# A change to a kernel

A Trainium2 kernel in Tile. Each change is traced through the code before it is run; then its result is given, and at the end why.

## The inputs

From the reference program:

~~~python
kernel_name = 'mk_metaformer_d2_conv_nhwc96_c025c0'
~~~

The reference program's inputs, by name, type and shape:

~~~text
x: float32 [8, 128, 128, 96]
L0_conv_w1: float32 [192, 96]
L0_conv_soa1_scale: float32 [1]
L0_conv_soa1_bias: float32 [1]
L0_conv_cw0: float32 [16, 9, 192, 2]
L0_conv_cw1: float32 [8, 4, 192, 2]
L0_conv_cw2: float32 [24, 13, 192, 2]
L0_conv_sp_w: float32 [48, 96]
L0_conv_bn_gamma: float32 [48]
L0_conv_bn_beta: float32 [48]
L0_conv_bn_mean: float32 [48]
L0_conv_bn_var: float32 [48]
L0_conv_fc1: float32 [36, 144]
L0_conv_mlp_scale: float32 [1]
L0_conv_mlp_bias: float32 [1]
L0_conv_fc2: float32 [576, 36]
L0_conv_w2: float32 [96, 192]
L0_ffn_W1: float32 [384, 96]
L0_ffn_b1: float32 [384]
L0_ffn_W2: float32 [96, 384]
L0_ffn_b2: float32 [96]
L1_conv_W_in: float32 [384, 96]
L1_conv_conv_w: float32 [192, 1, 3, 3]
L1_conv_conv_b: float32 [192]
L1_conv_x_proj_weight: float32 [2, 38, 192]
L1_conv_dt_projs_weight: float32 [2, 192, 6]
L1_conv_dt_projs_bias: float32 [2, 192]
L1_conv_A_logs: float32 [384, 16]
L1_conv_Ds: float32 [384]
L1_conv_W_out: float32 [96, 192]
L1_ffn_W1: float32 [384, 96]
L1_ffn_b1: float32 [384]
L1_ffn_W2: float32 [96, 384]
L1_ffn_b2: float32 [96]
~~~

## The kernel

This version passes the check below. Parts that the changes do not touch are left out, as marked.

~~~python
from contextlib import ExitStack
import concourse.bass as bass
import concourse.tile as tile
from concourse import mybir
from concourse.bass import ds
from concourse.masks import make_identity
from concourse._compat import with_exitstack
F32 = mybir.dt.float32
F16 = mybir.dt.float16
BF16 = mybir.dt.bfloat16
F8 = mybir.dt.float8e5
AF = mybir.ActivationFunctionType
ALU = mybir.AluOpType
PSUM = bass.MemoryType.PSUM
DRAM = bass.MemoryType.DRAM
B, H, W, C = 8, 128, 128, 96
L = H * W
M = 192
NS = 3
CWH = (16, 8, 24)
CWW = (9, 4, 13)
SC, RH = 48, 36
KW = 65
FF = 384
NST = 16
NR = 6
TC = 1024
NCH = L // TC
HB = TC // W
# ... lines 30 to 36 stand in the diff
    v = ap.rearrange("(p o) -> p o", o=1)
    return v if p0 is None else v[p0:p1]
def row(ap, parts):
    n = ap.shape[0]
    return ap.rearrange("(o c) -> o c", o=1).to_broadcast([parts, n])
def layer_norm(nc, pool, x, out, eps, mhalf):
    st = pool.tile([128, TG, 6], F32, tag="ln_st", name="ln_st")
    mv = pool.tile([128, TG, 2], F32, tag="ln_mv", name="ln_mv")
    for j in range(TG):
        nc.vector.bn_stats(st[:, j, :], x[:, j, :])
        nc.vector.bn_aggr(mv[:, j, :], st[:, j, :])
    ve = pool.tile([128, TG], F32, tag="ln_ve", name="ln_ve")
    nc.vector.tensor_scalar(ve, mv[:, :, 1], eps, None, ALU.add)
    rs = pool.tile([128, TG], F32, tag="ln_rs", name="ln_rs")
    nc.gpsimd.tensor_tensor(rs, ve, mhalf, ALU.pow)
    for j in range(TG):
        nc.vector.tensor_scalar(
            out[:, j, :],
            x[:, j, :],
            mv[:, j, 0:1],
            rs[:, j : j + 1],
            ALU.subtract,
            ALU.mult,
            saturate=False,
        )
class Ffn:
    def __init__(self, nc, cpool, lpool, name, w1t, b1, w2t, b2, ident8, mhalf):
        self.nc, self.ident8, self.mhalf = nc, ident8, mhalf
        w1f = lpool.tile([C, FF], F32, name=f"{name}_w1f")
        nc.sync.dma_start(w1f, w1t)
        self.w1 = cpool.tile([C, FF], F8, name=f"{name}_w1")
        nc.vector.tensor_copy(self.w1, w1f, saturate=False)
# ... lines 69 to 79 left out
        nc.sync.dma_start(b2f, row(b2, 128))
        b28 = lpool.tile([128, C], F8, name=f"{name}_b28")
        nc.vector.tensor_copy(b28, b2f, saturate=False)
        self.b2 = cpool.tile([128, 1, C], F32, name=f"{name}_b2")
        nc.vector.tensor_copy(self.b2[:, 0, :], b28)
    def __call__(self, pool, psum, x, out, tags):
# ... lines 86 to 96 left out
        nc.scalar.activation(xt, pt, AF.Copy, saturate=False)
        hq = pool.tile([128, FF // 128, nt], F8, tag="ff_hq", name="ff_hq")
        for k in range(FF // 128):
            ph = psum.tile([128, nt], F32, tag=th, name="ff_ph")
            nc.tensor.matmul(ph, self.w1[:, k * 128 : (k + 1) * 128], xt, start=True, stop=True)
            h1 = pool.tile([128, nt], F16, tag="ff_h1", name="ff_h1")
            nc.scalar.copy(h1, ph)
            h2 = pool.tile([128, nt], F16, tag="ff_h2", name="ff_h2")
            nc.vector.tensor_scalar(h2, h1, self.b1[:, k : k + 1], 0.0, ALU.add, ALU.max)
            nc.vector.tensor_copy(hq[:, k, :], h2, saturate=False)
        py = psum.tile([128, TG, C], F32, tag=ty, name="ff_py")
# ... lines 108 to 117 left out
        nc.scalar.copy(y1, py)
        y2 = pool.tile([128, TG, C], F16, tag="ff_y2", name="ff_y2")
        nc.gpsimd.tensor_tensor(y2, y1, self.b2.to_broadcast([128, TG, C]), ALU.add)
        nc.gpsimd.tensor_tensor(out, x, y2, ALU.add)
def upsample_filters(tc, p, tall):
    nc = tc.nc
    with ExitStack() as ctx:
        one = ctx.enter_context(tc.tile_pool(name="up1", bufs=1))
        two = ctx.enter_context(tc.tile_pool(name="up2", bufs=3))
        psum = ctx.enter_context(tc.tile_pool(name="upp", bufs=4, space=PSUM))
# ... lines 128 to 131 left out
        for s, src in enumerate((p.cw0, p.cw1, p.cw2)):
            nc.sync.dma_start(cw[32 * s : 32 * s + CWW[s], 0 : CWH[s], :], src)
        cwv = cw.rearrange("p h (m c) -> p h m c", c=2)
        G = 3
        for g in range(M // G):
            ps = psum.tile([96, G, 2, KW], F32, tag="up", name="up")
            for i in range(G):
                for c in range(2):
                    for s in range(NS):
                        q = slice(32 * s, 32 * s + CWW[s])
# ... lines 142 to 149 left out
            nc.scalar.copy(t, ps.rearrange("p g c k -> p g (c k)"))
            nc.sync.dma_start(tall[:, g * G : (g + 1) * G, :], t)
def layer0(tc, p, tall, x2d, xcd, zsd):
    nc = tc.nc
    with ExitStack() as ctx:
        cp = ctx.enter_context(tc.tile_pool(name="l0c", bufs=1))
        wk = ctx.enter_context(tc.tile_pool(name="l0w", bufs=2))
        psum = ctx.enter_context(tc.tile_pool(name="l0p", bufs=2, space=PSUM))
        ident = cp.tile([128, 128], F32, name="ident")
        make_identity(nc, ident)
        ident8 = cp.tile([128, 128], F8, name="ident8")
        nc.vector.tensor_copy(ident8, ident, saturate=False)
        mhalf = cp.tile([128, TG], F32, name="mhalf")
        nc.vector.memset(mhalf, -0.5)
        def load(name, src, shape):
            t = cp.tile(shape, F32, name=name)
            nc.sync.dma_start(t, src)
            return t
        cos = load("cos", p.cos, [128, 128])
        sin = load("sin", p.sin, [128, 128])
        fw = load("fw", p.fw, [128, 2 * KW])
        iw = load("iw", p.iw, [128, 128])
        rht = load("rht", p.rht, [96, 128])
        w1 = load("w1", p.w1t, [C, M])
        w2 = load("w2", p.w2t.rearrange("(k p) c -> p k c", p=C), [C, 2, C])
        spw = load("spw", p.spt, [C, SC])
        fc1a = load("fc1a", p.fc1t[0:C, :], [C, RH])
        fc1b = load("fc1b", p.fc1t[C : C + SC, :], [SC, RH])
        fc2 = load("fc2", p.fc2t, [RH, NS * M])
        win = load("win", p.wint, [C, 4 * C])
        s1 = load("s1", row(p.soa1_scale, 128), [128, 1])
        s1b = load("s1b", row(p.soa1_bias, 128), [128, 1])
        ms = load("ms", row(p.mlp_scale, RH), [RH, 1])
        mb = load("mb", row(p.mlp_bias, RH), [RH, 1])
        gam = load("gam", col(p.bn_gamma), [SC, 1])
        bet = load("bet", col(p.bn_beta), [SC, 1])
        bmean = load("bmean", col(p.bn_mean), [SC, 1])
        bvar = load("bvar", col(p.bn_var), [SC, 1])
        bns = cp.tile([SC, 1], F32, name="bns")
        nc.vector.tensor_scalar(bns, bvar, 1e-5, None, ALU.add)
        nc.gpsimd.tensor_tensor(bns, bns, mhalf[:SC, 0:1], ALU.pow)
        nc.vector.tensor_tensor(bns, bns, gam, ALU.mult)
        bnb = cp.tile([SC, 1], F32, name="bnb")
        nc.vector.tensor_tensor(bnb, bmean, bns, ALU.mult)
        nc.vector.tensor_tensor(bnb, bet, bnb, ALU.subtract)
        with tc.tile_pool(name="l0f", bufs=1) as lp:
            ffn = Ffn(nc, cp, lp, "f0", p.f0_w1t, p.f0_b1, p.f0_w2t, p.f0_b2, ident8, mhalf)
        img = cp.tile([128, M, H], F32, name="img")
        gacc = cp.tile([C, NTG], F32, name="gacc")
        sacc = cp.tile([SC, NTG], F32, name="sacc")
        rsel = cp.tile([96, M, 1], F32, name="rsel")
        with tc.For_i(0, B, 1) as b:
            for g in range(NTG):
                xt = wk.tile([128, TG, C], F32, tag="x", name="xt", bufs=3)
                nc.sync.dma_start(
                    xt,
                    p.x[ds(b, 1), g * TG : (g + 1) * TG, :, :].rearrange("o h w c -> w (o h) c"),
# ... lines 207 to 210 left out
                for j in range(TG):
                    nc.tensor.transpose(pt[:, j * 128 : (j + 1) * 128], xn[:, j, :], ident)
                xnt = wk.tile([C, TG * 128], F32, tag="xnt", name="xnt")
                nc.scalar.activation(xnt, pt, AF.Copy, accum_out=gacc[:, g : g + 1])
                pp = psum.tile([SC, TG * 128], F32, tag="p2", name="pp")
                nc.tensor.matmul(pp, spw, xnt, start=True, stop=True)
                sj = wk.tile([SC, TG * 128], F32, tag="sj", name="sj")
                nc.scalar.activation(
                    sj, pp, AF.Relu, bias=bnb, scale=bns, accum_out=sacc[:, g : g + 1]
                )
                for jj in range(TG // 2):
                    px = psum.tile([128, 2, M], F32, tag="p1", name="px")
                    for j in range(2):
                        h = 2 * jj + j
                        nc.tensor.matmul(
                            px[:, j, :], xnt[:, h * 128 : (h + 1) * 128], w1, start=True, stop=True
                        )
                    r = wk.tile([128, 2, M], F32, tag="r", name="r")
                    nc.scalar.activation(r, px, AF.Relu)
                    q = wk.tile([128, 2, M], F32, tag="q", name="q")
                    nc.vector.scalar_tensor_tensor(q, r, s1, r, ALU.mult, ALU.mult)
                    h = g * TG + 2 * jj
                    nc.gpsimd.tensor_scalar(
                        img[:, :, h : h + 2].rearrange("p m h -> p h m"), q, s1b, None, ALU.add
# ... lines 235 to 237 left out
            gm = wk.tile([C, 1], F32, tag="gm", name="gm")
            nc.vector.tensor_scalar(gm, gs, 1.0 / L, None, ALU.mult)
# ... lines 240 to 242 left out
            nc.vector.tensor_scalar(sm, ss, 1.0 / L, None, ALU.mult)
            ph = psum.tile([RH, 1], F32, tag="p0", name="ph")
            nc.tensor.matmul(ph, fc1a, gm, start=True, stop=False)
# ... lines 246 to 249 left out
            nc.vector.scalar_tensor_tensor(h2, hr, ms, hr, ALU.mult, ALU.mult)
            hm = wk.tile([RH, 1], F32, tag="hm", name="hm")
            nc.vector.tensor_tensor(hm, h2, mb, ALU.add)
            hb = wk.tile([RH, 96], F32, tag="hb", name="hb")
            nc.vector.tensor_copy(hb, hm.to_broadcast([RH, 96]))
            lg = wk.tile([96, NS, M], F32, tag="lg", name="lg", bufs=1)
            for s in range(NS):
                pl = psum.tile([96, M], F32, tag="p1", name="pl")
                nc.tensor.matmul(pl, hb, fc2[:, s * M : (s + 1) * M], start=True, stop=True)
                nc.scalar.copy(lg[:, s, :], pl)
            mx = wk.tile([96, M], F32, tag="mx", name="mx", bufs=1)
            nc.vector.tensor_tensor(mx, lg[:, 0, :], lg[:, 1, :], ALU.max)
            nc.vector.tensor_tensor(mx, mx, lg[:, 2, :], ALU.max)
            for s in range(NS):
                nc.vector.tensor_tensor(lg[:, s, :], lg[:, s, :], mx, ALU.subtract)
            nc.scalar.activation(lg, lg, AF.Exp)
            sw = wk.tile([96, M], F32, tag="sw", name="sw", bufs=1)
            nc.vector.tensor_tensor(sw, lg[:, 0, :], lg[:, 1, :], ALU.add)
            nc.vector.tensor_tensor(sw, sw, lg[:, 2, :], ALU.add)
            nc.vector.reciprocal(sw, sw)
            for s in range(NS):
                q = slice(32 * s, 32 * s + 32)
                nc.vector.tensor_tensor(rsel[q, :, 0], lg[q, s, :], sw[q, :], ALU.mult)
            G = 3
            for g in range(M // G):
                m0 = g * G
                tm = wk.tile([96, G, 2 * KW], F32, tag="tm", name="tm", bufs=3)
                nc.sync.dma_start(tm, tall[:, m0 : m0 + G, :])
                tr = wk.tile([96, G, 2 * KW], F32, tag="tr", name="tr")
                nc.gpsimd.tensor_tensor(
                    tr, tm, rsel[:, m0 : m0 + G, :].to_broadcast([96, G, 2 * KW]), ALU.mult
# ... lines 281 to 284 left out
                nc.scalar.copy(cb.rearrange("p g c k -> p g (c k)"), pc)
# ... lines 286 to 289 left out
                nc.scalar.copy(sp[:, :, 0 : 2 * KW], pw)
                nc.vector.tensor_scalar(
                    sp[:, :, 2 * KW : 3 * KW], pw[:, :, 0:KW], -1.0, None, ALU.mult
# ... lines 293 to 298 left out
                nc.vector.tensor_tensor(
                    yr, pf, cb[:, :, 0:1, :].to_broadcast([128, G, 2, KW]), ALU.mult
                )
                yi = wk.tile([128, G, 2, KW], F32, tag="yi", name="yi")
                nc.vector.tensor_tensor(
                    yi, pf, cb[:, :, 1:2, :].to_broadcast([128, G, 2, KW]), ALU.mult
# ... lines 305 to 307 left out
                nc.gpsimd.tensor_tensor(la[:, :, 0:KW], yr[:, :, 0, :], yi[:, :, 1, :], ALU.subtract)
                nc.gpsimd.tensor_tensor(
                    la[:, :, KW:128], yr[:, :, 1, 1 : KW - 1], yi[:, :, 0, 1 : KW - 1], ALU.add
                )
                nc.vector.scalar_tensor_tensor(
                    lb[:, :, 0:KW], yr[:, :, 1, :], -1.0, yi[:, :, 0, :], ALU.mult, ALU.subtract
                )
                nc.scalar.copy(lb[:, :, KW:128], la[:, :, 1 : KW - 1])
# ... lines 316 to 319 left out
                nc.scalar.copy(img[:, m0 : m0 + G, :], pz)
            for g in range(NTG):
                xt = wk.tile([128, TG, C], F32, tag="x", name="xt", bufs=3)
                nc.sync.dma_start(
                    xt,
                    p.x[ds(b, 1), g * TG : (g + 1) * TG, :, :].rearrange("o h w c -> w (o h) c"),
                )
                xs = wk.tile([C, 2, TG * 128], F32, tag="xs", name="xs")
                for k in range(2):
# ... lines 329 to 339 left out
                    else:
                        nc.scalar.copy(xs[:, k, :], ps)
# ... lines 342 to 352 left out
                nc.vector.tensor_tensor(x1, xt, po, ALU.add)
                x2 = wk.tile([128, TG, C], F32, tag="x2", name="x2")
                ffn(wk, psum, x1, x2, ("p1", "p2", "p3"))
                nc.sync.dma_start(
                    x2d[ds(b, 1), g * TG : (g + 1) * TG, :, :].rearrange("o h w c -> w (o h) c"),
# ... lines 358 to 362 left out
                for j in range(TG):
                    nc.tensor.transpose(pt[:, j * 128 : (j + 1) * 128], xn[:, j, :], ident)
                xnt = wk.tile([C, TG * 128], F32, tag="xnt", name="xnt")
                nc.vector.tensor_copy(xnt, pt)
                xz = wk.tile([128, 3, TG, W], F32, tag="xz", name="xz")
                for k in range(3):
                    pi = psum.tile([128, TG, W], F32, tag="p2", name="pi")
# ... lines 370 to 378 left out
                    elif k == 1:
                        nc.vector.tensor_copy(xz[0:64, k], pi[0:64])
                        nc.scalar.activation(xz[64:128, k], pi[64:128], AF.Silu)
                    else:
                        nc.scalar.activation(xz[:, k], pi, AF.Silu)
                r0 = 1 + g * TG
                t0 = g * TG * W
                for src, lo, hi in ((xz[:, 0], 0, 128), (xz[0:64, 1], 128, M)):
                    nc.sync.dma_start(
                        xcd[ds(b, 1), lo:hi, r0 : r0 + TG, :].rearrange("o d h w -> d (o h) w"), src
                    )
                for src, lo, hi in ((xz[64:128, 1], 0, 64), (xz[:, 2], 64, M)):
                    nc.sync.dma_start(
                        zsd[ds(b, 1), lo:hi, t0 : t0 + TG * W].rearrange("o d t -> d (o t)"),
                        src.rearrange("d h w -> d (h w)"),
                    )
def tile_parts(bp, t):
    if t < 2:
        return [(slice(0, 128), 2 * bp + t, slice(0, 128))]
    return [(slice(64 * q, 64 * q + 64), 2 * bp + q, slice(128, M)) for q in range(2)]
def scan_layer(tc, p, xcd, zsd, ud, yfd, gd, dld, bcd):
    nc = tc.nc
    HALF = TC // 2
    NG = NST // 4
    NB = M // 32
    with ExitStack() as ctx:
        cp = ctx.enter_context(tc.tile_pool(name="scc", bufs=1))
        wk = ctx.enter_context(tc.tile_pool(name="scw", bufs=2))
        w1 = ctx.enter_context(tc.tile_pool(name="sc1", bufs=1))
        psa = ctx.enter_context(tc.tile_pool(name="scpa", bufs=2, space=PSUM))
        ps1 = ctx.enter_context(tc.tile_pool(name="scp1", bufs=1, space=PSUM))
        ident = cp.tile([128, 128], F32, name="ident")
        make_identity(nc, ident)
        selx = cp.tile([128, 4, 128], F32, name="selx")
        nc.sync.dma_start(selx, p.selx)
        sely = cp.tile([128, 32], F32, name="sely")
        nc.sync.dma_start(sely, p.sely)
        kinds = (
            [(slice(0, 128), slice(0, 128))],
            [(slice(0, 64), slice(128, M)), (slice(64, 128), slice(128, M))],
        )
        cwt = cp.tile([128, 2, 9], F32, name="cwt")
        cbt = cp.tile([128, 2], F32, name="cbt")
        dtb = cp.tile([128, 2, 2], F32, name="dtb")
        dsk = cp.tile([128, 2, 2], F32, name="dsk")
        for k, parts in enumerate(kinds):
            for q, c in parts:
                nc.sync.dma_start(cwt[q, k, :], p.conv_w[c, :])
                nc.sync.dma_start(cbt[q, k : k + 1], col(p.conv_b, c.start, c.stop))
                for d in range(2):
                    lo, hi = d * M + c.start, d * M + c.stop
                    nc.sync.dma_start(dtb[q, d, k : k + 1], col(p.dt_b, lo, hi))
                    nc.sync.dma_start(dsk[q, d, k : k + 1], col(p.ds, lo, hi))
        at = cp.tile([128, 2, NB, NG], F32, name="at")
        for i in range(4):
            for d in range(2):
                for kb in range(NB):
                    lo = d * M + 32 * kb
                    nc.sync.dma_start(
                        at[32 * i : 32 * i + 32, d, kb, :], p.a_logs[lo : lo + 32, i::4]
                    )
        nc.scalar.activation(at, at, AF.Exp)
        nc.vector.tensor_scalar(at, at, -1.0, None, ALU.mult)
        cdiag = cp.tile([128, 2, 9, 128], F32, name="cdiag")
        ddiag = cp.tile([128, 2, 128], F32, name="ddiag")
        dsum = cp.tile([128, 2], F32, name="dsum")
        nc.vector.tensor_tensor(dsum, dsk[:, 0, :], dsk[:, 1, :], ALU.add)
        for k in range(2):
            for j in range(9):
                nc.vector.tensor_scalar(
                    cdiag[:, k, j, :], ident, cwt[:, k, j : j + 1], None, ALU.mult
                )
            nc.vector.tensor_scalar(ddiag[:, k, :], ident, dsum[:, k : k + 1], None, ALU.mult)
# ... lines 452 to 458 stand in the diff
                for q, b, c in tile_parts(0, t):
                    for lo, n, at0 in (
                        (NR, NST, b * NST),
                        (NR + NST, NST, 2 * NST + b * NST),
# ... lines 463 to 652 stand in the diff
        cp = ctx.enter_context(tc.tile_pool(name="l1c", bufs=1))
        wk = ctx.enter_context(tc.tile_pool(name="l1w", bufs=3))
        psum = ctx.enter_context(tc.tile_pool(name="l1p", bufs=2, space=PSUM))
        ident8 = cp.tile([128, 128], F8, name="ident8")
        mhalf = cp.tile([128, TG], F32, name="mhalf")
        nc.vector.memset(mhalf, -0.5)
        with tc.tile_pool(name="l1f", bufs=1) as lp:
            ident = lp.tile([128, 128], F32, name="ident")
            make_identity(nc, ident)
            nc.vector.tensor_copy(ident8, ident, saturate=False)
            ffn = Ffn(nc, cp, lp, "f1", p.f1_w1t, p.f1_b1, p.f1_w2t, p.f1_b2, ident8, mhalf)
        wo0 = cp.tile([128, C], F32, name="wo0")
        nc.sync.dma_start(wo0, p.woutt[0:128, :])
        wo1 = cp.tile([64, C], F32, name="wo1")
        nc.sync.dma_start(wo1, p.woutt[128:M, :])
        with tc.For_i(0, B, 1) as b:
            for g in range(NTG):
                tok = slice(g * TG * W, (g + 1) * TG * W)
                g0 = wk.tile([128, TG * W], F32, tag="g0", name="g0")
                nc.sync.dma_start(g0, gd[ds(b, 1), 0:128, tok].rearrange("o d t -> d (o t)"))
                g1 = wk.tile([64, TG * W], F32, tag="g1", name="g1")
                nc.sync.dma_start(g1, gd[ds(b, 1), 128:M, tok].rearrange("o d t -> d (o t)"))
                x2 = wk.tile([128, TG, C], F32, tag="x2", name="x2")
                nc.sync.dma_start(
                    x2,
                    x2d[ds(b, 1), g * TG : (g + 1) * TG, :, :].rearrange("o h w c -> w (o h) c"),
                )
                po = psum.tile([128, TG, C], F32, tag="p0", name="po")
                for j in range(TG):
                    js = slice(j * 128, (j + 1) * 128)
                    nc.tensor.matmul(po[:, j, :], g0[:, js], wo0, start=True, stop=False)
                    nc.tensor.matmul(po[:, j, :], g1[:, js], wo1, start=False, stop=True)
                x3 = wk.tile([128, TG, C], F32, tag="x3", name="x3")
                nc.vector.tensor_tensor(x3, x2, po, ALU.add)
                y = wk.tile([128, TG, C], F32, tag="y", name="y")
                ffn(wk, psum, x3, y, ("p1", "p2", "p3"))
                nc.sync.dma_start(
                    out[ds(b, 1), g * TG : (g + 1) * TG, :, :].rearrange("o h w c -> w (o h) c"), y
                )
@with_exitstack
def kernel_body(ctx: ExitStack, tc: tile.TileContext, p: Params, out: bass.AP):
    nc = tc.nc
    dp = ctx.enter_context(tc.tile_pool(name="scratch", bufs=1, space=DRAM))
    tall = dp.tile([96, M, 2 * KW], F32, name="tall")
# ... lines 697 to 707 stand in the diff
        for b in range(B):
            for c in (slice(0, 128), slice(128, M)):
                n = c.stop - c.start
                nc.sync.dma_start(xcd[b, c, 0, :], z[:n, 0:W])
# ... lines 712 to 720 stand in the diff
    layer1_tail(tc, p, x2d, gd, out)
def _cubic(t, a=-0.75):
    t = abs(t)
    if t <= 1.0:
        return (a + 2) * t**3 - (a + 3) * t**2 + 1.0
    if t < 2.0:
        return a * t**3 - 5 * a * t**2 + 8 * a * t - 4 * a
    return 0.0
def _constants():
    import numpy as np
    def resize(old, new):
        r = np.zeros((new, old), np.float32)
        for j in range(new):
            s = j * (old - 1) / (new - 1)
            f = int(np.floor(s))
            for k in range(-1, 3):
                r[j, min(max(f + k, 0), old - 1)] += _cubic(s - (f + k))
        return r
    i = np.arange(128)
    cos = np.cos(2 * np.pi * (np.outer(i, i) % 128) / 128)
    sin = np.sin(2 * np.pi * (np.outer(i, i) % 128) / 128)
    fw = np.concatenate([cos[:, :KW], -sin[:, :KW]], 1) / 128
    k = np.full((KW, 1), 2.0)
    k[0] = k[KW - 1] = 1.0
    iw = np.concatenate([k * cos[:KW], -2 * sin[1 : KW - 1]], 0) / 128
    rht = np.zeros((96, H))
    rwt = np.zeros((96, KW))
    for s in range(NS):
        rht[32 * s : 32 * s + CWH[s]] = resize(CWH[s], H).T
        rwt[32 * s : 32 * s + CWW[s]] = resize(CWW[s], KW).T
    selx = np.zeros((128, 4, 128))
    sely = np.zeros((128, 32))
    for j in range(32):
        for i in range(4):
            sely[32 * i + j, j] = 1
            for r in range(4):
                selx[32 * r + j, r, 32 * i + j] = 1
    made = {"cos": cos, "sin": sin, "fw": fw, "iw": iw, "rht": rht, "rwt": rwt, "selx": selx, "sely": sely}
    return {n: np.ascontiguousarray(a, dtype=np.float32) for n, a in made.items()}
def kernel(**inputs):
# ... lines 761 to 764 left out
    given = {
# ... lines 766 to 787 left out
        "dtt": a["L1_conv_dt_projs_weight"].transpose(0, 2, 1),
        "dt_b": a["L1_conv_dt_projs_bias"].reshape(2 * M),
        "a_logs": a["L1_conv_A_logs"],
        "ds": a["L1_conv_Ds"],
# ... lines 792 to 802 left out
    arrays, p = {}, Params()
    for n, v in given.items():
        v = np.ascontiguousarray(v)
        arrays[f"in_{n}_dram"] = v
        t = nc.dram_tensor(f"in_{n}_dram", v.shape, mybir.dt.from_np(v.dtype), kind="ExternalInput")
        setattr(p, n, t.ap())
    out = nc.dram_tensor("out_0_dram", (B, H, W, C), F32, kind="ExternalOutput").ap()
# ... lines 810 to 813 left out
~~~

## The check

Each version is built for the chip and then run in the instruction-level simulator with its race detector on. The run must end, and the outputs must be finite and agree with the reference within bounds. A version can fail by a data race, a semaphore race, a deadlock, NaN or inf, wrong values, a read of memory that it has not written, or a refusal by the build. The simulator fills memory that was never written with NaN and refuses most reads of bytes that still belong to an earlier tile. Tile gives a tile its slot at its first write; tiles of one tag take their slots in the order in which the code first writes them, while other ready work may be reordered; a deadlock over slots is found when the kernel is built.

## Change 1, to the kernel above

~~~diff
--- before.py
+++ after.py
@@ -30,7 +30,6 @@
 TG = 4
 NTG = H // TG
 XROWS = H + 2 + HB
-UCH = NCH + 2
 class Params:
     pass
 def col(ap, p0=None, p1=None):
@@ -452,7 +451,7 @@
         NX = 4 * NST + 2 * NR
         xpw = cp.tile([128, 2, 3, NX], F32, name="xpw")
         nc.vector.memset(xpw, 0.0)
-        dtw = cp.tile([2 * NR, 2, 3, 128], F32, name="dtw")
+        dtw = cp.tile([NX, 2, 3, 128], F32, name="dtw")
         nc.vector.memset(dtw, 0.0)
         for d in range(2):
             for t in range(3):
@@ -463,190 +462,323 @@
                         (0, NR, 4 * NST + b * NR),
                     ):
                         nc.sync.dma_start(xpw[q, d, t, at0 : at0 + n], p.xpt[d, c, lo : lo + n])
-                    nc.sync.dma_start(dtw[b * NR : (b + 1) * NR, d, t, q], p.dtt[d, :, c])
-        sets = []
-        for s in range(2):
-            k = Params()
-            k.s = s
-            k.u = [cp.tile([128, TC], F32, name=f"u{s}{t}") for t in range(3)]
-            k.du = [cp.tile([128, TC], F32, name=f"du{s}{t}") for t in range(3)]
-            sets.append(k)
-        h0 = cp.tile([128, 12 * NG], F32, name="h0")
+                    lo = 4 * NST + b * NR
+                    nc.sync.dma_start(dtw[lo : lo + NR, d, t, q], p.dtt[d, :, c])
+        h0 = cp.tile([128, 2, 12 * NG], F32, name="h0")
         def halves():
             return [(i, slice(i * HALF, (i + 1) * HALF)) for i in range(2)]
         def kind(t):
             return 0 if t < 2 else 1
-        def prepare(bp, d, k, c):
-            if d == 0:
-                for t in range(3):
+        def conv_steps(plan, bp, c, at0, gap):
+            def load(t, st):
+                def f():
                     xin = wk.tile([128, HB + 2, W + 2], F32, tag="xin", name="xin")
                     nc.gpsimd.memset(xin[:, :, 0:1], 0.0)
                     nc.gpsimd.memset(xin[:, :, W + 1 : W + 2], 0.0)
-                    for q, b, ch in tile_parts(bp, t):
+                    for q, b, ch in tile_parts(0, t):
                         nc.sync.dma_start(
-                            xin[q, :, 1 : W + 1], xcd[b, ch, ds(c * HB, HB + 2), :]
+                            xin[q, :, 1 : W + 1],
+                            xcd[ds(bp * 2 + b, 1), ch, c * HB : c * HB + HB + 2, :].rearrange(
+                                "o d h w -> (o d) h w"
+                            ),
                         )
-                    for i, hs in halves():
-                        pv = ps1.tile([128, HB // 2, W], F32, tag="pp", name="pv")
-                        for j in range(9):
-                            r = i * (HB // 2) + j // 3
-                            nc.tensor.matmul(
-                                pv,
-                                cdiag[:, kind(t), j, :],
-                                xin[:, r : r + HB // 2, j % 3 : j % 3 + W],
-                                start=(j == 0),
-                                stop=(j == 8),
-                            )
-                        nc.scalar.activation(
-                            k.u[t][:, hs],
-                            pv.rearrange("p h w -> p (h w)"),
-                            AF.Identity,
-                            bias=cbt[:, kind(t) : kind(t) + 1],
+                    st["xin"] = xin
+                return f
+            def taps(t, st, i, js):
+                def f():
+                    if js[0] == 0:
+                        st["pv"] = ps1.tile([128, HB // 2, W], F32, tag="pp", name="pv")
+                    for j in js:
+                        r = i * (HB // 2) + j // 3
+                        nc.tensor.matmul(
+                            st["pv"],
+                            cdiag[:, kind(t), j, :],
+                            st["xin"][:, r : r + HB // 2, j % 3 : j % 3 + W],
+                            start=(j == 0),
+                            stop=(j == 8),
                         )
+                return f
+            def evict(t, st, i, hs):
+                def f():
+                    if i == 0:
+                        st["pre"] = wk.tile([128, TC], F32, tag="pre", name="pre")
+                    nc.scalar.activation(
+                        st["pre"][:, hs],
+                        st["pv"].rearrange("p h w -> p (h w)"),
+                        AF.Identity,
+                        bias=cbt[:, kind(t) : kind(t) + 1],
+                    )
+                return f
+            def silu(t, st):
+                def f():
+                    nc.scalar.activation(st["pre"], st["pre"], AF.Silu)
+                    nc.scalar.preload_act_table_set("natural_log_exp_and_others")
+                    nc.sync.dma_start(ud[t, :, c * TC : (c + 1) * TC], st["pre"])
+                return f
+            for t in range(3):
+                st = {}
+                at = at0 + 16 * gap * t
+                plan(at - 4 * gap, load(t, st))
+                for i, hs in halves():
+                    for n, js in enumerate(((0, 1), (2, 3), (4, 5), (6, 7), (8,))):
+                        plan(at + gap * (7 * i + n), taps(t, st, i, js))
+                    plan(at + gap * (7 * i + 5.5), evict(t, st, i, hs))
+                plan(at + gap * 14, silu(t, st))
+        def prepare_steps(plan, d, c, k, at0):
+            def load():
+                k.u = []
                 for t in range(3):
-                    nc.scalar.activation(k.u[t], k.u[t], AF.Silu)
-                    nc.sync.dma_start(ud[bp, t, :, ds((c + 1) * TC, TC)], k.u[t])
-            else:
-                for t in range(3):
-                    nc.sync.dma_start(k.u[t], ud[bp, t, :, ds((c + 1) * TC, TC)])
-            dt = w1.tile([2 * NR, TC], F32, tag="dt", name="dt")
-            bc = w1.tile([4 * NST, TC], F32, tag="bc", name="bc")
+                    u = wk.tile([128, TC], F32, tag=f"u{t}", name="u")
+                    nc.sync.dma_start(u, ud[t, :, c * TC : (c + 1) * TC])
+                    k.u.append(u)
+                k.du = [None] * 3
+            def project(i, hs):
+                def f():
+                    if i == 0:
+                        k.bc = w1.tile([NX, TC], F32, tag="bc", name="bc")
+                    px = ps1.tile([NX, HALF], F32, tag="pp", name="px")
+                    for t in range(3):
+                        nc.tensor.matmul(
+                            px, xpw[:, d, t, :], k.u[t][:, hs], start=(t == 0), stop=(t == 2)
+                        )
+                    nc.scalar.copy(k.bc[:, hs], px)
+                return f
+            def store_bc():
+                nc.sync.dma_start(bcd[k.s], k.bc[0 : 4 * NST])
+            def delta(t, st, i, hs):
+                bias = dtb[:, d, kind(t) : kind(t) + 1]
+                def f():
+                    if i == 0:
+                        st["e"] = w1.tile([128, TC], F32, tag="e", name="e")
+                        st["r"] = w1.tile([128, TC], F32, tag="rl", name="rl")
+                    pd = ps1.tile([128, HALF], F32, tag="pp", name="pd")
+                    nc.tensor.matmul(
+                        pd, dtw[4 * NST : NX, d, t, :], k.bc[4 * NST : NX, hs], start=True, stop=True
+                    )
+                    nc.scalar.activation(st["e"][:, hs], pd, AF.Abs, bias=bias)
+                    nc.scalar.activation(st["r"][:, hs], pd, AF.Relu, bias=bias)
+                return f
+            def exp(st):
+                nc.scalar.activation(st["e"], st["e"], AF.Exp, scale=-1.0)
+            def onep(st):
+                st["w"] = w1.tile([128, TC], F32, tag="w", name="w")
+                nc.scalar.activation(st["w"], st["e"], AF.Copy, bias=1.0)
+            def log(st):
+                st["l"] = w1.tile([128, TC], F32, tag="l", name="l")
+                nc.scalar.activation(st["l"], st["w"], AF.Ln)
+            def lost(st):
+                nc.vector.scalar_tensor_tensor(
+                    st["e"], st["w"], -1.0, st["e"], ALU.add, ALU.subtract
+                )
+            def sub(st):
+                nc.gpsimd.tensor_tensor(st["l"], st["l"], st["e"], ALU.subtract)
+            def add(st):
+                nc.gpsimd.tensor_tensor(st["l"], st["l"], st["r"], ALU.add)
+            def store(t, st):
+                nc.sync.dma_start(dld[k.s, t], st["l"])
+            def mul(t, st):
+                k.du[t] = wk.tile([128, TC], F32, tag=f"du{t}", name="du")
+                nc.gpsimd.tensor_tensor(k.du[t], st["l"], k.u[t], ALU.mult)
+            plan(at0, load)
             for i, hs in halves():
-                px = ps1.tile([NX, HALF], F32, tag="pp", name="px")
-                for t in range(3):
-                    nc.tensor.matmul(
-                        px, xpw[:, d, t, :], k.u[t][:, hs], start=(t == 0), stop=(t == 2)
-                    )
-                nc.scalar.copy(bc[:, hs], px[0 : 4 * NST])
-                nc.scalar.copy(dt[:, hs], px[64 : 64 + 2 * NR])
-            nc.sync.dma_start(bcd[k.s], bc)
-            for t in range(3):
-                e = w1.tile([128, TC], F32, tag="e", name="e")
-                r = w1.tile([128, TC], F32, tag="rl", name="rl")
-                bias = dtb[:, d, kind(t) : kind(t) + 1]
+                plan(at0 + 3 + i, project(i, hs))
+            plan(at0 + 5, store_bc)
+            for n, t in enumerate((0, 2, 1)):
+                st = {}
+                at = at0 + 5 + 9 * n
                 for i, hs in halves():
-                    pd = ps1.tile([128, HALF], F32, tag="pp", name="pd")
-                    nc.tensor.matmul(pd, dtw[:, d, t, :], dt[:, hs], start=True, stop=True)
-                    nc.scalar.activation(e[:, hs], pd, AF.Abs, bias=bias)
-                    nc.scalar.activation(r[:, hs], pd, AF.Relu, bias=bias)
-                nc.scalar.activation(e, e, AF.Exp, scale=-1.0)
-                w = w1.tile([128, TC], F32, tag="w", name="w")
-                nc.scalar.activation(w, e, AF.Copy, bias=1.0)
-                l = w1.tile([128, TC], F32, tag="l", name="l")
-                nc.scalar.activation(l, w, AF.Ln)
-                nc.vector.scalar_tensor_tensor(e, w, -1.0, e, ALU.add, ALU.subtract)
-                nc.gpsimd.tensor_tensor(l, l, e, ALU.subtract)
-                nc.gpsimd.tensor_tensor(l, l, r, ALU.add)
-                nc.sync.dma_start(dld[k.s, t], l)
-                nc.gpsimd.tensor_tensor(k.du[t], l, k.u[t], ALU.mult)
-        def scan_pair(bp, d, k, c, t, rr, bt, ct):
-            b, ch = (2 * bp + t, 64 * rr) if t < 2 else (2 * bp + rr, 128)
-            y = ps1.tile([128, HALF], F32, tag="y", name="y")
-            def outer(x):
-                return x[b, ch : ch + 64, ds(c * TC, TC)].rearrange(
-                    "(k d) (h t) -> k h d t", k=2, h=2
-                )
-            if d == 1:
-                yf = wk.tile([128, HALF], F32, tag="yf", name="yf")
-                nc.sync.dma_start(yf, yfd[bp, 2 * t + rr, :, ds(c * HALF, HALF)])
-                zs = wk.tile([128, HALF], F32, tag="zs", name="zs")
-                src = outer(zsd)
-                for k2 in range(2):
-                    for i in range(2):
-                        at0 = 64 * k2 + 32 * i
-                        nc.sync.dma_start(zs[at0 : at0 + 32, :], src[k2, i])
-                nc.tensor.matmul(y, ident, yf, start=True, stop=False)
-            for k2 in range(2):
-                r = 2 * rr + k2
-                kb = r if t < 2 else 4 + k2
-                dlb = wk.tile([128, TC], F32, tag="dlb", name="dlb", bufs=4)
-                nc.sync.dma_start(
-                    dlb,
-                    dld[k.s, t, 32 * r : 32 * r + 32, :]
-                    .rearrange("(o d) t -> o d t", o=1)
-                    .to_broadcast([4, 32, TC]),
-                )
-                dub = ps1.tile([128, TC], F32, tag="dub", name="dub")
-                for i, hs in halves():
-                    nc.tensor.matmul(
-                        dub[:, hs], selx[:, r, :], k.du[t][:, hs], start=True, stop=True
-                    )
-                for j in range(NG):
-                    da = psa.tile([128, TC], F32, tag="da", name="da")
-                    nc.scalar.activation(da, dlb, AF.Exp, scale=at[:, d, kb, j : j + 1])
-                    db = wk.tile([128, TC], F32, tag="db", name="db")
-                    nc.vector.tensor_tensor(db, bt[j], dub, ALU.mult)
-                    h = wk.tile([128, TC], F32, tag="h", name="h", bufs=3)
-                    n = (4 * t + r) * NG + j
-                    init = h0[:, n : n + 1]
-                    if d == 0:
-                        nc.vector.tensor_tensor_scan(h, da, db, init, op0=ALU.mult, op1=ALU.add)
-                        nc.scalar.copy(init, h[:, TC - 1 : TC])
-                    else:
-                        nc.vector.tensor_tensor_scan(
-                            h[:, ::-1], da[:, ::-1], db[:, ::-1], init, op0=ALU.mult, op1=ALU.add
-                        )
-                        nc.scalar.copy(init, h[:, 0:1])
-                    hc = wk.tile([128, TC], F32, tag="hc", name="hc")
-                    nc.gpsimd.tensor_tensor(hc, h, ct[j], ALU.mult)
-                    for i, hs in halves():
-                        q = slice(64 * k2 + 32 * i, 64 * k2 + 32 * i + 32)
-                        nc.tensor.matmul(
-                            y[q, :],
-                            sely,
-                            hc[:, hs],
-                            start=(d == 0 and j == 0),
-                            stop=(d == 0 and j == NG - 1),
-                        )
-                if d == 1:
-                    for i, hs in halves():
-                        q = slice(64 * k2 + 32 * i, 64 * k2 + 32 * i + 32)
-                        nc.tensor.matmul(
-                            y[q, :],
-                            ddiag[:, kind(t), 32 * r : 32 * r + 32],
-                            k.u[t][:, hs],
-                            start=False,
-                            stop=True,
-                        )
-            yo = wk.tile([128, HALF], F32, tag="yo", name="yo")
-            if d == 0:
-                nc.scalar.copy(yo, y)
-                nc.sync.dma_start(yfd[bp, 2 * t + rr, :, ds(c * HALF, HALF)], yo)
-            else:
-                nc.vector.tensor_tensor(yo, zs, y, ALU.mult)
-                dst = outer(gd)
-                for k2 in range(2):
-                    for i in range(2):
-                        at0 = 64 * k2 + 32 * i
-                        nc.sync.dma_start(dst[k2, i], yo[at0 : at0 + 32, :])
-        def scan_batch(bp, d, k, c, b2):
-            bt, ct = [], []
-            for name, at0, out in (("bt", 0, bt), ("ct", 2 * NST, ct)):
-                for j in range(NG):
-                    x = wk.tile([128, TC], F32, tag=name, name=name, bufs=5)
-                    lo = at0 + b2 * NST + 4 * j
+                    plan(at + i, delta(t, st, i, hs))
+                plan(at + 2, lambda st=st: exp(st))
+                plan(at + 3, lambda st=st: onep(st))
+                plan(at + 4, lambda st=st: log(st))
+                plan(at + 4.5, lambda st=st: lost(st))
+                plan(at + 5.5, lambda st=st: sub(st))
+                plan(at + 6.5, lambda st=st: add(st))
+                plan(at + 7.5, lambda t=t, st=st: store(t, st))
+                plan(at + 7.5, lambda t=t, st=st: mul(t, st))
+        def scan_steps(plan, bp, d, c, k, at0):
+            bt, ct = {}, {}
+            def load_bc(b2, what, j):
+                base, out = (0, bt) if what == "bt" else (2 * NST, ct)
+                def f():
+                    x = wk.tile([128, TC], F32, tag=what, name=what, bufs=5)
+                    lo = base + b2 * NST + 4 * j
                     nc.sync.dma_start(
                         x,
                         bcd[k.s, lo : lo + 4, :]
                         .rearrange("i (o t) -> i o t", o=1)
                         .to_broadcast([4, 32, TC]),
                     )
-                    out.append(x)
-            for t, rr in ((b2, 0), (b2, 1), (2, b2)):
-                scan_pair(bp, d, k, c, t, rr, bt, ct)
-        for bp in range(B // 2):
-            for d in range(2):
-                nc.vector.memset(h0, 0.0)
-                prepare(bp, d, sets[0], 0 if d == 0 else NCH - 1)
-                with tc.For_i(0, NCH // 2, 1) as it:
-                    for s in range(2):
-                        if d == 0:
-                            c, nxt = it * 2 + s, it * 2 + (s + 1)
-                        else:
-                            c, nxt = it * -2 + (NCH - 1 - s), it * -2 + (NCH - 2 - s)
-                        scan_batch(bp, d, sets[s], c, 0)
-                        prepare(bp, d, sets[1 - s], nxt)
-                        scan_batch(bp, d, sets[s], c, 1)
+                    out[b2, j] = x
+                return f
+            def load_delta(blk):
+                t, r = blk["t"], blk["r"]
+                def f():
+                    blk["dl"] = wk.tile([128, TC], F32, tag="dlb", name="dlb", bufs=3)
+                    nc.sync.dma_start(
+                        blk["dl"],
+                        dld[k.s, t, 32 * r : 32 * r + 32, :]
+                        .rearrange("(o d) t -> o d t", o=1)
+                        .to_broadcast([4, 32, TC]),
+                    )
+                return f
+            def spread(blk):
+                def f():
+                    blk["du"] = ps1.tile([128, TC], F32, tag="dub", name="dub")
+                    for i, hs in halves():
+                        nc.tensor.matmul(
+                            blk["du"][:, hs],
+                            selx[:, blk["r"], :],
+                            k.du[blk["t"]][:, hs],
+                            start=True,
+                            stop=True,
+                        )
+                return f
+            def decay(blk, j, un):
+                def f():
+                    un["da"] = psa.tile([128, TC], F32, tag="da", name="da")
+                    nc.scalar.activation(
+                        un["da"], blk["dl"], AF.Exp, scale=at[:, d, blk["kb"], j : j + 1]
+                    )
+                return f
+            def inject(blk, j, un):
+                def f():
+                    un["db"] = wk.tile([128, TC], F32, tag="db", name="db")
+                    nc.vector.tensor_tensor(un["db"], bt[blk["b2"], j], blk["du"], ALU.mult)
+                return f
+            def scan(blk, j, un):
+                n = (4 * blk["t"] + blk["r"]) * NG + j
+                un["init"] = h0[:, d, n : n + 1]
+                def f():
+                    h = un["h"] = wk.tile([128, TC], F32, tag="h", name="h", bufs=3)
+                    da, db = un["da"], un["db"]
+                    if d == 1:
+                        h, da, db = h[:, ::-1], da[:, ::-1], db[:, ::-1]
+                    nc.vector.tensor_tensor_scan(
+                        h, da, db, un["init"], op0=ALU.mult, op1=ALU.add
+                    )
+                return f
+            def keep(un):
+                def f():
+                    last = TC - 1 if d == 0 else 0
+                    nc.scalar.copy(un["init"], un["h"][:, last : last + 1])
+                return f
+            def read(blk, j, un):
+                def f():
+                    un["hc"] = wk.tile([128, TC], F32, tag="hc", name="hc", bufs=3)
+                    nc.gpsimd.tensor_tensor(un["hc"], un["h"], ct[blk["b2"], j], ALU.mult)
+                return f
+            def total(blk, j, un, pr):
+                def f():
+                    y = pr["y"]
+                    for i, hs in halves():
+                        q = slice(64 * blk["k2"] + 32 * i, 64 * blk["k2"] + 32 * i + 32)
+                        nc.tensor.matmul(
+                            y[q, :],
+                            sely,
+                            un["hc"][:, hs],
+                            start=(d == 0 and j == 0),
+                            stop=(d == 0 and j == NG - 1),
+                        )
+                    if d == 1 and j == NG - 1:
+                        r = blk["r"]
+                        for i, hs in halves():
+                            q = slice(64 * blk["k2"] + 32 * i, 64 * blk["k2"] + 32 * i + 32)
+                            nc.tensor.matmul(
+                                y[q, :],
+                                ddiag[:, kind(blk["t"]), 32 * r : 32 * r + 32],
+                                k.u[blk["t"]][:, hs],
+                                start=False,
+                                stop=True,
+                            )
+                return f
+            def outer(x, pr):
+                return x[ds(bp * 2 + pr["b2"], 1), pr["ch"] : pr["ch"] + 64, c * TC : (c + 1) * TC].rearrange(
+                    "o (k d) (h t) -> k h (o d) t", k=2, h=2
+                )
+            def load_pair(pr):
+                def f():
+                    if d == 1:
+                        pr["yf"] = wk.tile([128, HALF], F32, tag="yf", name="yf")
+                        nc.sync.dma_start(pr["yf"], yfd[pr["m"], :, c * HALF : (c + 1) * HALF])
+                        pr["zs"] = wk.tile([128, HALF], F32, tag="zs", name="zs")
+                        src = outer(zsd, pr)
+                        for n in range(4):
+                            nc.sync.dma_start(
+                                pr["zs"][32 * n : 32 * n + 32, :], src[n // 2, n % 2]
+                            )
+                return f
+            def open_pair(pr):
+                def f():
+                    pr["y"] = ps1.tile([128, HALF], F32, tag="y", name="y")
+                    if d == 1:
+                        nc.tensor.matmul(pr["y"], ident, pr["yf"], start=True, stop=False)
+                return f
+            def close_pair(pr):
+                def f():
+                    yo = wk.tile([128, HALF], F32, tag="yo", name="yo")
+                    if d == 0:
+                        nc.scalar.copy(yo, pr["y"])
+                        nc.sync.dma_start(yfd[pr["m"], :, c * HALF : (c + 1) * HALF], yo)
+                    else:
+                        nc.vector.tensor_tensor(yo, pr["zs"], pr["y"], ALU.mult)
+                        dst = outer(gd, pr)
+                        for n in range(4):
+                            nc.sync.dma_start(dst[n // 2, n % 2], yo[32 * n : 32 * n + 32, :])
+                return f
+            pairs = [(b2, t, rr) for b2 in range(2) for t, rr in ((b2, 0), (b2, 1), (2, b2))]
+            for m, (b2, t, rr) in enumerate(pairs):
+                gm = at0 + 8 * m
+                pr = {"b2": b2, "ch": 64 * rr if t < 2 else 128, "m": m}
+                if m % 3 == 0:
+                    for j in range(NG):
+                        plan(gm - 5 + j, load_bc(b2, "bt", j))
+                        plan(gm - 4 + j, load_bc(b2, "ct", j))
+                plan(gm - 6, load_pair(pr))
+                plan(gm + 1.9, open_pair(pr))
+                for k2 in range(2):
+                    gb = gm + 4 * k2
+                    r = 2 * rr + k2
+                    blk = {"t": t, "r": r, "k2": k2, "b2": b2, "kb": r if t < 2 else 4 + k2}
+                    plan(gb - 7, load_delta(blk))
+                    plan(gb - 1.5, spread(blk))
+                    units = [{} for _ in range(NG)]
+                    for j, un in enumerate(units):
+                        g = gb + j
+                        plan(g - 1, decay(blk, j, un))
+                        plan(g + 1 - 0.05, keep(un))
+                        plan(g + 1, read(blk, j, un))
+                        plan(g + 2, total(blk, j, un, pr))
+                    for at1, f, j in (
+                        (0.00, inject, 0),
+                        (0.01, inject, 1),
+                        (0.02, scan, 0),
+                        (1.00, inject, 2),
+                        (1.01, scan, 1),
+                        (2.00, inject, 3),
+                        (2.01, scan, 2),
+                        (3.00, scan, 3),
+                    ):
+                        plan(gb + at1, f(blk, j, units[j]))
+                plan(gm + 9.1, close_pair(pr))
+        jobs = [(0, c) for c in range(NCH)] + [(1, c) for c in reversed(range(NCH))]
+        UN = 12 * NG
+        with tc.For_i(0, B // 2, 1) as bp:
+            with tc.manual_schedule():
+                steps = []
+                def plan(at, f):
+                    steps.append((at, len(steps), f))
+                plan(-300, lambda: nc.vector.memset(h0, 0.0))
+                for n, (d, c) in enumerate(jobs):
+                    k = Params()
+                    k.s = n % 4
+                    at0 = UN * n
+                    scan_steps(plan, bp, d, c, k, at0)
+                    prepare_steps(plan, d, c, k, at0 - UN + 5)
+                    if d == 0:
+                        conv_steps(plan, bp, c, at0 - 2 * UN + 4, 0.95)
+                for _, _, f in sorted(steps, key=lambda x: x[:2]):
+                    f()
 def layer1_tail(tc, p, x2d, gd, out):
     nc = tc.nc
     with ExitStack() as ctx:
@@ -697,11 +829,11 @@
     x2d = dp.tile([B, H, W, C], F32, name="x2d")
     xcd = dp.tile([B, M, XROWS, W], F32, name="xcd")
     zsd = dp.tile([B, M, L], F32, name="zsd")
-    ud = dp.tile([B // 2, 3, 128, UCH * TC], F32, name="ud")
-    yfd = dp.tile([B // 2, 6, 128, L // 2], F32, name="yfd")
+    ud = dp.tile([3, 128, L], F32, name="ud")
+    yfd = dp.tile([6, 128, L // 2], F32, name="yfd")
     gd = dp.tile([B, M, L], F32, name="gd")
-    dld = dp.tile([2, 3, 128, TC], F32, name="dld")
-    bcd = dp.tile([2, 4 * NST, TC], F32, name="bcd")
+    dld = dp.tile([4, 3, 128, TC], F32, name="dld")
+    bcd = dp.tile([4, 4 * NST, TC], F32, name="bcd")
     with tc.tile_pool(name="zero", bufs=1) as zp:
         z = zp.tile([128, (HB + 1) * W], F32, name="z")
         nc.vector.memset(z, 0.0)
@@ -712,9 +844,6 @@
                 nc.sync.dma_start(
                     xcd[b, c, H + 1 : XROWS, :], z[:n, :].rearrange("p (h w) -> p h w", w=W)
                 )
-        for bp in range(B // 2):
-            for t in range(3):
-                nc.sync.dma_start(ud[bp, t, :, 0:TC], z[:, 0:TC])
     upsample_filters(tc, p, tall)
     layer0(tc, p, tall, x2d, xcd, zsd)
     scan_layer(tc, p, xcd, zsd, ud, yfd, gd, dld, bcd)
~~~

### Trace

1. The diff, in order.
 - `UCH` goes.
 - `dtw` becomes `[NX, 2, 3, 128]`, loaded at rows `4 * NST + b * NR`.
 - The `sets` of `u`/`du` tiles go. `h0` gains a direction dimension.
 - `prepare` becomes `conv_steps` and `prepare_steps`: PSUM tag "pp", SBUF tags "xin", "pre", `u{t}`, `du{t}`, "bc", "e", "rl", "w", "l".
 - `scan_pair`/`scan_batch` become `scan_steps`: tags "y", "dub", "da", "db", "h", "hc", "dlb", "bt", "ct", "yf", "zs", "yo".
 - The loop runs over `bp`, with sorted closures inside `tc.manual_schedule()`.
 - `ud` and `yfd` lose the batch-pair dimension, `dld` and `bcd` get four slots, and the zero fill of `ud` goes.

2. Operands of `dtw`. NX = 64 + 12 = 76. The matmul takes `dtw[64:76]` and `k.bc[64:76]`, both starting at partition 64, an allowed row-tile start, with K = 12. `memset(dtw, 0.0)` precedes the loads. `k.bc` has all 76 rows written by `nc.scalar.copy(k.bc[:, hs], px)`. This closes.

3. PSUM space. `psa` holds "da": 4 KiB, two banks, two slots, so 4 banks. `ps1` has one slot per tag: "pp" 1 bank, "y" 1, "dub" 2. The total is 8 of 8. It fits, and "pp" has exactly one slot.

4. Who writes `ud` before it is read? Conv of job n runs at 48(n-2)+4. Its last `silu` is at 4 + 30.4 + 13.3 = 47.7 in that frame, so before 48(n-1). Prepare of job n loads at 48(n-1)+5. For d = 1, job 16 has c = 15, stored by the conv of job 15 around 48·13+47.7, long before its load at 48·15+5. The removed zero padding served only the extra chunks at both ends, which are no longer indexed. This closes.

5. Does `h0` carry over correctly? Direction 0 uses `h0[:, 0, n]` and direction 1 uses `h0[:, 1, n]`; both are cleared at -300, before any scan. `keep` of unit j is planned at g+0.95. Scan 0 is at gb+0.02, scan 1 at gb+1.01 (its keep at gb+1.95), and scan 3 at gb+3 (its keep at gb+3.95). The order holds.

6. Rotation of "da" (2 slots). Decay j is at gb+j-1. Decay 2 at gb+1 needs scan 0 (gb+0.02), decay 3 at gb+2 needs scan 1 (gb+1.01), and the next block's decay 0 at gb+3 needs scan 2 (gb+2.01). "db" likewise: inject 2 at gb+1 follows scan 0, and inject 3 at gb+2 follows scan 1 at gb+1.01. Both close.

7. "y" and "dub" (1 slot each). The last `total` of a pair is at gm+4+3+2 = gm+9, `close_pair` at gm+9.1, the next `open_pair` at gm+9.9, and its first total at gm+10. For "dub", the last inject is at gb+2 and the next spread at gb+2.5. Both close.

8. "bt"/"ct" (5 slots). The next group's bt1 at gm+20 needs the old bt0, last read by inject 0 at gm+20. The tie goes to the earlier insertion, the inject. ct1 at gm+21 likewise ties with the read of ct0, inserted earlier. "dlb" (3 slots): the load three blocks on is at gb+5, after the last decay at gb+2. `u{t}` (2 slots): the load for job n+2 is at 48n+53, the last use by job n at 48n+49. These close.

9. "pp" (1 slot) has three users: `pv`, `px`, `pd`. In a frame starting at 48m, prepare of job m+1 starts at 5. Projects are planned at 8 and 9; deltas at 10, 11, then 19, 20, then 28, 29. Conv of job m+2 starts at 4 with gap 0.95. For t = 0, i = 0 the taps are at 4, 4.95, 5.9, 6.85, 7.8, and the evict is at 4 + 0.95·5.5 = 9.225. Does the project at 8 find the slot free?

10. The emitted order there is: all five tap groups into `pv`; then at 8 the matmuls into `px` and `nc.scalar.copy(k.bc[:, hs], px)`; then at 9 a second `px`; then at 9.225 the activation reading `st["pv"]`. `px` cannot take the slot until `pv` is released, which needs that evict. The evict is on ScalarE, behind the copy of `px`. The copy waits for the `px` matmul, which waits for the slot, which waits for the evict. The Trainium skill's PSUM page calls the ScalarE queue strict FIFO, so the queue itself does not break this ring.

11. For i = 1 the case is harder. The taps are at 10.65, 11.6, 12.55, 13.5, 14.45 and the evict at 15.875. The second `delta` of t = 0 is at 11. In TensorE order that is tap group 0 into `pv`, the `pd` matmul, then tap group 1 into the same `pv`. `pd` needs `pv` released; release needs tap groups behind `pd`. The Trainium skill's TensorE page says matmuls start and complete in program order, with only LDWEIGHTS pulled ahead. For t = 1, the tap at 19.2 and the delta at 20 repeat it, with the evict at 24.425.

12. Is the overlap present on the trips that exist? Job 0's prepare starts at -43 and projects at -40. Job 1's conv (d = 0, c = 1) starts at -44, with its first evict at -38.775. So the first meeting is at -40, in the prologue. In the middle, frame m = 5 holds conv of job 7 and prepare of job 6. The last conv is job 15, in frame 13, with prepare of job 14. Every frame from -1 to 13 has it.

13. Could scheduling lift the evict over `px`? Slots of one tag follow first writes, and ordinary scheduling may move other ready work, including the taps and the evict. Here the steps are inside `tc.manual_schedule()`, sorted by hand, with "y", "dub" and "da" placed to suit a literal order. Its implementation is not printed. If it keeps the traced order, the ring is certain; if it only ranks, the ring may open.

14. Weighing. The SBUF rotations, carries and DRAM reuse checked above hold. The one break found is the single "pp" slot: `px` and `pd` are opened while `pv` still awaits later instructions on the same engines. In the traced order it is met on every schedule and before any value is produced, so a slot cycle at build is the expected failure. The residual doubt is how literally the manual block is taken.

Verdict before the run: it deadlocks (chance of passing: 24 in 100).

### Result

The version deadlocked.

~~~text
DeadlockException: Deadlock detected!
Tile px_10127 (needed by I-10128, InstMatmult from kernel.py::541) is waiting for a slot of tag 'pp' of pool 'scp1' (bufs=1); all of that tag's slots are held by pv_10110.
If the tiles on a line above must be live at the same time, raise bufs= for their tag or give some of them another tag.
  line 939, in kernel: with tile.TileContext(nc) as tc:
~~~

## Trying a fix

Step 10 found it: `px_10127` needs the only "pp" slot while `pv_10110` holds it, its `evict` planned later. Step 11 adds `pd`. The call `conv_steps(..., at0 - 2 * UN + 4, 0.95)` must place every `pv` life clear of all `px` and `pd` steps.

~~~diff
--- before.py
+++ after.py
@@ -777,5 +777,5 @@
                     prepare_steps(plan, d, c, k, at0 - UN + 5)
                     if d == 0:
-                        conv_steps(plan, bp, c, at0 - 2 * UN + 4, 0.95)
+                        conv_steps(plan, bp, c, at0 - 3 * UN + 30, 0.56)
                 for _, _, f in sorted(steps, key=lambda x: x[:2]):
                     f()
~~~

Modulo 48, `px` and `pd` stand at 8 to 29. The last evict comes 44.5 gaps after the first tap, so `pv` lives from 30 to 54.92, before the next 56. The last `silu` falls at `at0 - 88.24`, ahead of the `ud` load at `at0 - 43`. No space is added, and the other rotations stay as traced. The remaining risk is a race or a numerical fault that the deadlock hid. Chance of passing: 82 in 100.

The patched version passed the check.

The run confirms that with every `pv` life clear of `px` and `pd` the build finds no slot cycle and the check passes; the patched version was not run on a chip. The patch cures the fault. It gives up the spread of the conv steps over the whole frame, hence their interleaving with the projects and deltas, and plans conv earlier. Moving the projects and deltas in `prepare_steps` would be another place.

## Why change 1 failed

The deciding rule is the message's: a tile gets no slot while all of its tag's slots are held. A slot comes free only after its tile's last use, and here that use, the evict's read of `pv`, was emitted later. The same tag and `bufs=1` stand in the passing kernel. There, each `pv` was followed at once by its `nc.scalar.activation`, before any `px` or `pd`.

On a chip. The build stops while the instructions are being ordered, so no program exists and nothing reaches a chip.

The trace in hindsight. The forecast before the first run was right. Steps 9, 10 and 12 decided it, and they hold. Step 13 left open whether `tc.manual_schedule()` keeps the sorted order, as its code is not printed. The result shows that it did not lift the evict over `px`. Step 11's `pd` between tap groups is the same fault met later. The build stopped before it, so no run shows it alone, and the patched version has no such overlap. Step 4 is inexact on one point that does not bear on the failure: the removed zero fill wrote only `ud[bp, t, :, 0:TC]`, the extra chunk at the low end, while the extra chunk at the high end was stored by the old `prepare`.

To carry over. When steps are interleaved by planned times under `tc.manual_schedule()`, lay out for each tag the interval from first write to last use of every tile, and check that at no point more of them overlap than the tag has slots, the first prologue job included. With one slot, as for "pp", no other tile of the tag may be first written inside a tile's interval when a remaining use of that tile stands, on its engine, behind that write or behind work that waits for it.
